# A change to a kernel

A Trainium2 kernel in Tile. Each change is traced through the code before it is run; then its result is given, and at the end why.

## The inputs

From the reference program:

~~~python
kernel_name = 'mk_recurrent_d1_jaxref_r8_9c4b99'
~~~

The reference program's inputs, by name, type and shape:

~~~text
L0_attn_u: float32 [2, 1024, 512]
L0_attn_Lambda_ri: float32 [64, 2]
L0_attn_p_ri: float32 [64, 2]
L0_attn_q_ri: float32 [64, 2]
L0_attn_Vc_ri: float32 [64, 64, 2]
L0_attn_Ct_ri: float32 [1, 64, 2]
L0_attn_Bp: float32 [64, 1]
L0_attn_D: float32 [1]
L0_attn_log_step: float32 [1]
L0_ffn_w1: float32 [1376, 512]
L0_ffn_w3: float32 [1376, 512]
L0_ffn_w2: float32 [512, 1376]
L0_ffn_lora_A1: float32 [16, 512]
L0_ffn_lora_B1: float32 [1376, 16]
L0_ffn_lora_A3: float32 [16, 512]
L0_ffn_lora_B3: float32 [1376, 16]
L0_ffn_lora_A2: float32 [16, 1376]
L0_ffn_lora_B2: float32 [512, 16]
~~~

## The kernel

This version passes the check below. Parts that the changes do not touch are left out, as marked.

~~~python
# ... lines 1 to 3 stand in the diff
import concourse.bass as bass
import concourse.tile as tile
from concourse import mybir
from concourse.masks import make_identity, make_upper_triangular
from concourse._compat import with_exitstack
F32 = mybir.dt.float32
I32 = mybir.dt.int32
AF = mybir.ActivationFunctionType
ALU = mybir.AluOpType
P = 128
DIM = 512
NDC = DIM // P
NST = 64
HID = 1376
NHC = (HID + P - 1) // P
R = 16
LORA_SCALE = 32.0 / 16.0
EPS = 1e-5
TB = 512
NTT = TB // P
NPAIR = NHC // 2
LAST = 2 * NPAIR
LASTR = HID - LAST * P
HALF = DIM // 2
JW = 2 * P
LSPLIT = 6 * P
A_AT = {1: 0, 2: 1, 3: 6, 4: 2, 5: 3, 6: 4, 7: 5}
B_AT = {1: 0, 2: 1, 3: 2, 4: 6, 5: 3, 6: 4, 7: 5}
PLACES = ((1, 0), (6, 3), (7, 5), (5, 6), (2, 8), (3, 9), (4, 11))
def newton_rsqrt(nc, pool, v, shape):
# ... lines 34 to 38 left out
    for _ in range(3):
        nc.vector.tensor_tensor(t, y, y, ALU.mult)
        nc.vector.scalar_tensor_tensor(t, t, -0.5, v, ALU.mult, ALU.mult)
        nc.vector.scalar_tensor_tensor(y, t, 1.5, y, ALU.add, ALU.mult)
    return y
def exp_neg(nc, pool, x, times):
    magic = 1.5 * 2.0**23
    n = pool.tile([P, 1], F32, tag="ex_n", name="ex_n")
    nx = pool.tile([P, 1], F32, tag="ex_x", name="ex_x")
    r = pool.tile([P, 1], F32, tag="ex_r", name="ex_r")
# ... lines 49 to 69 stand in the diff
    ctx: ExitStack,
    tc: tile.TileContext,
    x: bass.AP,
    s4_par: bass.AP,
    vcT: bass.AP,
    bp: bass.AP,
    w1T: bass.AP,
    w3T: bass.AP,
    w2T: bass.AP,
# ... lines 79 to 82 left out
    a2: bass.AP,
    b2T: bass.AP,
    half_row: bass.AP,
    half_col: bass.AP,
    dft: bass.AP,
    out: bass.AP,
):
    nc = tc.nc
# ... lines 91 to 97 stand in the diff
        tc.tile_pool(name="dram", bufs=1, space=bass.MemoryType.DRAM)
    )
    small = ctx.enter_context(tc.tile_pool(name="small", bufs=2))
    psum = ctx.enter_context(
        tc.tile_pool(name="psum", bufs=1, space=bass.MemoryType.PSUM)
    )
    banks = {"x": 2, "y": 2, "w": 2, "aux": 2}
    def bank(tag):
        return psum.tile([P, 512], F32, tag=tag, name=tag, bufs=banks[tag])
    def aux():
        return bank("aux")
# ... lines 109 to 111 left out
    ident = const.tile([P, P], F32, name="ident")
    tri = const.tile([P, P], F32, name="tri")
    conv = const.tile([P, DIM], F32, name="conv")
    xpool = ctx.enter_context(tc.tile_pool(name="xpool", bufs=1))
    wpool = ctx.enter_context(tc.tile_pool(name="wpool", bufs=2))
    xr = xpool.tile([P, 3, NSB, 2, TB], F32, name="xr")
# ... lines 118 to 120 left out
    upool = up.enter_context(tc.tile_pool(name="upool", bufs=1))
    xt = upool.tile([P, 4, NSB, 2, TB], F32, name="xt")
    t_in = {
        i: tinpool.tile([P, 7, TB], F32, name=f"t_in{i}") for i in (6, 7, 4)
    }
    b12 = [
        upool.tile([P, 2, TB], F32, tag=tag, name=f"b12_{sb}")
        for sb, tag in enumerate(("u3_one", "u3_three"))
# ... lines 129 to 213 stand in the diff
            return t_in[j][:, n, :]
        s, k = {1: (0, 0), 2: (0, 1), 5: (1, 0), 3: (1, 1)}[j]
        return (xr[:, n] if n < 3 else xt[:, n - 3])[:, s, k, :]
    lora = {}
    def load_lora(srcs, queue):
        lora["d"] = const.tile([P, DIM], F32, tag="lo_d", name="lo_d")
        lora["h"] = const.tile([P, LSPLIT], F32, tag="lo_h", name="lo_h")
        for half, (lo, hi) in enumerate(((0, LSPLIT), (LSPLIT, HID))):
            for i, (d, h) in enumerate(srcs):
                rows = slice(32 * (len(srcs) * half + i), 32 * (len(srcs) * half + i) + R)
                queue.dma_start(out=lora["d"][rows, :], in_=d)
                queue.dma_start(out=lora["h"][rows, : hi - lo], in_=h[:, lo:hi])
    def lora_factors(group, n, lo, width):
        half = int(lo >= LSPLIT)
        rows = slice(32 * (n * half + group), 32 * (n * half + group) + R)
        lo -= half * LSPLIT
        return lora["d"][rows, :], lora["h"][rows, lo : lo + width]
    def lora_product(ps, v, dc, lo, n, start=True):
# ... lines 232 to 240 left out
    def merge(to, ps):
        nc.vector.scalar_tensor_tensor(to, ps, LORA_SCALE, to, mult, add)
    def load_pair(c):
        w = wpool.tile([P, 8, 2, 2, P], F32, tag="w", name="w")
        for v, src in enumerate((w1T, w3T)):
            for half in range(2):
                slot = (1, 2, 0, 3)[2 * v + half]
                rows = src[half * HALF : (half + 1) * HALF, 2 * c * P : 2 * (c + 1) * P]
                nc.sync.dma_start(
                    out=w[:, slot].rearrange("p k m h -> p k (m h)"),
                    in_=rows.rearrange("(k p) h -> p k h", p=P),
                )
        return w
    def merge_pair(c, w, half, tag="aux"):
        ps = [bank(tag), bank(tag)]
        for k in range(2):
            for v in range(2):
# ... lines 258 to 273 stand in the diff
        s[j] = upool.tile([P, 7, P], F32, tag=f"s{j}", name=f"s{j}")
        first, second, op = {
            1: (a21, a22, add),
            2: (s.get(5), a11, sub),
            3: (a11, a21, sub),
            4: (a12, s.get(6), sub),
        }[name]
        nc.vector.tensor_tensor(s[j], first, second, op)
    def weight_operand(w, s, i, j):
        n = A_AT[i]
        if j in (1, 2, 4):
            k, m = {1: (0, 0), 2: (1, 0), 4: (1, 1)}[j]
# ... lines 286 to 297 stand in the diff
            for v in range(2):
                lora_product(
# ... lines 300 to 309 stand in the diff
        nc.vector.tensor_tensor(s[:, 2], a11, a21, sub)
        nc.vector.tensor_tensor(s[:, 3], a12, s[:, 1], sub)
        return [a11, a12, a22, *(s[:, i] for i in range(4))]
    w2 = {}
    def load_w2():
        load_lora(((b2T, a2),), nc.sync)
        w2["a"] = wpool.tile([P, 8, DIM], F32, tag="w", name="w2_a")
        w2["b"] = const.tile([P, 3, DIM], F32, tag="w2b", name="w2_b")
# ... lines 318 to 324 left out
    def w2_chunk(fc):
        return w2["a"][:, fc] if fc < 8 else w2["b"][: P if fc < LAST else LASTR, fc - 8]
    def merge_down(fc):
        rows = P if fc < LAST else LASTR
        ps = aux()
        d, h = lora_factors(0, 1, fc * P, rows)
        nc.tensor.matmul(
            ps[:rows, :],
            lhsT=h,
            rhs=d,
# ... lines 335 to 377 stand in the diff
                lhsT=s4["vc"][:, c, :, :].rearrange("m h n -> m (h n)"),
                rhs=s4["bp"],
# ... lines 380 to 407 stand in the diff
                lhsT=s4["res"][:, lc * P : (lc + 1) * P],
                rhs=s4["wv"].rearrange("p v c -> p (v c)"),
# ... lines 410 to 441 stand in the diff
            a_r, a_i = ar[:, lc : lc + 1], ai[:, lc : lc + 1]
# ... lines 443 to 454 stand in the diff
                e_r, e_i = edft[:, 0, lc, :], edft[:, 1, lc, :]
                z_r, z_i = zr[:, lc, :], zi[:, lc, :]
                for sign, z, e in (
                    ((0, z_r, e_r), (1, z_i, e_i)),
# ... lines 459 to 461 left out
                )[lc * t1 % 4]:
                    terms[sign].append((z, e))
            for sign, ps in enumerate((plus, minus)):
                for n, (z, e) in enumerate(terms[sign]):
                    nc.tensor.matmul(
                        ps[:, t1 * P : (t1 + 1) * P],
                        lhsT=z,
                        rhs=e,
# ... lines 470 to 481 stand in the diff
                ps,
                lhsT=lhsT,
                rhs=rhs,
                start=first and i == 0,
                stop=i == len(pairs) - 1,
                skip_group_check=True,
            )
    class Chain:
        def __init__(self, pairs, rows, keep, got):
            self.pairs, self.rows, self.keep, self.got = pairs, rows, keep, got
        def snapshot(self, o):
            t = self.keep(o)[: self.rows, :]
# ... lines 494 to 500 stand in the diff
            if i == 1:
                self.x = bank("x")[:rows, :]
            elif i == 7:
                self.y = bank("y")[:rows, :]
            to = self.w if i == 2 else self.y if i in (7, 4) else self.x
            product(to, self.pairs(i), i in (1, 7))
            if i == 1:
# ... lines 508 to 522 stand in the diff
                "j p t -> p j t"
            ),
            in_=g.rearrange("p (j t) -> p j t", j=NJ),
        )
    class Gate:
# ... lines 528 to 540 stand in the diff
        def pairs(i):
            n = B_AT[i]
            b = xr[:, n, sb] if n < 3 else xt[:, n - 3, sb]
# ... lines 544 to 551 stand in the diff
    def pair_chains(c, w, s, order):
        st = {}
        def at(name, o):
            key, n = (name + "_one", o - 11) if o < 20 else (name + "_three", o - 21)
            if key not in st:
                st[key] = upool.tile(
                    [P, 2, TB], F32, tag=key, name=key, bufs=2 if key == "ua_three" else 1
                )
            return st[key][:, n, :]
        def plus(o, to, a, b):
            (nc.vector if o < 20 else nc.gpsimd).tensor_tensor(to, a, b, add)
        def chain(j):
            gate = (
# ... lines 565 to 602 left out
    def conv_product(lhs, sb, tok):
        y = aux()
        for sc in range(NDC):
            nc.tensor.matmul(
                y[:, sc * P :],
                lhsT=lhs[sc // 2][:, sb, sc % 2, tok],
                rhs=conv[:, : DIM - sc * P],
                start=(sc == 0),
# ... lines 611 to 688 stand in the diff
                )
        else:
# ... lines 691 to 704 stand in the diff
            g_in[grp] = pool.tile([P, NHC, 2, JW], F32, tag="g2", name="g2", bufs=1)
        for lo in chunks:
            rows, hi = (P, lo + 2) if lo < LAST else (LASTR, NHC)
            nc.sync.dma_start(
                out=g_in[grp][:rows, lo:hi], in_=g_dram[grp, :rows, lo:hi]
            )
    def second_stage():
        tin.close()
        pool = second["pool"] = ctx.enter_context(
            tc.tile_pool(name="second", bufs=1, side="right", reuse_waits="tile")
        )
        b12 = second["b12"] = pool.tile([P, NSB, 2, TB], F32, name="b12_again")
# ... lines 717 to 720 left out
        wld = pool.tile([P, HALF], F32, name="wld")[:LASTR, :]
        pieces = ((w2["a"], 0, 4), (w2["b"], 4, 1))
        b11, b21, b12_, b22 = (
# ... lines 724 to 730 left out
        tw = [tw3[:, 0], tw3[:, 1], tw3[:, 2], tw1]
        cut = [[t[:, lo : lo + m] for _, lo, m in pieces] for t in tw]
        for to, one, other in (
            (0, b12_, b11),
            (1, b22, cut[0]),
# ... lines 736 to 743 stand in the diff
            [w2_chunk(k + 2 * c)[:, n * HALF : (n + 1) * HALF] for c in range(NPAIR)]
            for n in range(2)
            for k in range(2)
# ... lines 747 to 828 stand in the diff
    lp, lc, j = np.arange(P)[:, None], np.arange(NDC)[None, :], np.arange(P)
    l = 4 * lp + lc
    cos, sin = np.cos(np.pi * l / DIM), np.sin(np.pi * l / DIM)
    turn = 2.0 * np.pi * (l[:, :, None] * j % DIM) / DIM
    return {
        "half_row": np.concatenate([cos.T.ravel(), sin.T.ravel()])[None, :].astype(np.float32),
        "half_col": np.stack([cos, sin, cos / DIM, sin / DIM], axis=1).astype(np.float32),
        "dft": np.stack([np.cos(turn), np.sin(turn)], axis=1).astype(np.float32),
# ... lines 837 to 848 left out
    s4_par = np.concatenate(
        [
            np.concatenate([states, states], axis=0),
            np.broadcast_to(attn("log_step").reshape(1, 1), (P, 1)),
            np.broadcast_to(attn("D").reshape(1, 1), (P, 1)),
        ],
# ... lines 855 to 890 left out
~~~

## The check

Each version is built for the chip and then run in the instruction-level simulator with its race detector on. The run must end, and the outputs must be finite and agree with the reference within bounds. A version can fail by a data race, a semaphore race, a deadlock, NaN or inf, wrong values, a read of memory that it has not written, or a refusal by the build. The simulator fills memory that was never written with NaN and refuses most reads of bytes that still belong to an earlier tile. Tile gives a tile its slot at its first write; tiles of one tag take their slots in the order in which the code first writes them, while other ready work may be reordered; a deadlock over slots is found when the kernel is built. The race detector takes semaphore waits and drains, with what follows from them, as order. Queue order serves between TensorE's matmuls and transposes, except in the row-tile case below; on another engine it does not order a compute instruction's write after an earlier compute instruction's read, whatever the distance. It also counts as data races, when nothing orders them, two engines on one PSUM bank and 32-partition quadrant, reads included; two matmuls from different row tiles of one tiling mode into one bank and quadrant; and two Pool instructions in which different Q7 cores both read or both write the same 16 partitions, the cores being counted from each operand's start partition. A wait on an engine's compute instruction covers its earlier compute instructions. Most reads of SBUF or PSUM bytes last written under another tensor's name are refused, padding included.

## Change 1, to the kernel above

~~~diff
--- before.py
+++ after.py
@@ -1,3 +1,5 @@
+import heapq
+import itertools
 import math
 from collections import deque
 from contextlib import ExitStack
@@ -49,21 +51,31 @@
     p = pool.tile([P, 1], F32, tag="ex_p", name="ex_p")
     two_n = pool.tile([P, 1], I32, tag="ex_2n", name="ex_2n")
     nc.vector.tensor_scalar(nx, x, -1.0, None, ALU.mult)
+    yield
     nc.vector.tensor_scalar(n, nx, math.log2(math.e), magic, ALU.mult, ALU.add)
+    yield
     nc.vector.tensor_scalar(n, n, magic, None, ALU.subtract)
+    yield
     nc.vector.tensor_scalar(n, n, -126.0, 127.0, ALU.max, ALU.min)
+    yield
     nc.vector.scalar_tensor_tensor(r, n, -0.693359375, nx, ALU.mult, ALU.add)
+    yield
     nc.vector.scalar_tensor_tensor(r, n, 2.12194440e-4, r, ALU.mult, ALU.add)
+    yield
     nc.vector.tensor_scalar(
         p, r, 1.0 / math.factorial(8), 1.0 / math.factorial(7), ALU.mult, ALU.add
     )
+    yield
     for k in range(6, -1, -1):
         nc.vector.tensor_scalar(p, p, r, 1.0 / math.factorial(k), ALU.mult, ALU.add)
+        yield
     nc.vector.tensor_scalar(two_n, n, 127.0, 2.0**23, ALU.add, ALU.mult)
+    yield
     out = pool.tile([P, 1], F32, tag="ex_out", name="ex_out")
     nc.vector.scalar_tensor_tensor(
         out, p, times, two_n.bitcast(F32), ALU.mult, ALU.mult
     )
+    yield
     return out
 @with_exitstack
 def s4_gated_ffn(
@@ -91,7 +103,10 @@
     NB = x.shape[0] // TB
     NSB = NB // 2
     NJ = TB // JW
-    ctx.enter_context(tc.manual_schedule(engines={mybir.EngineType.PE}))
+    et = mybir.EngineType
+    ctx.enter_context(
+        tc.manual_schedule(engines={et.PE, et.DVE, et.Activation, et.Pool})
+    )
     add, sub, mult = ALU.add, ALU.subtract, ALU.mult
     const = ctx.enter_context(tc.tile_pool(name="const", bufs=1))
     dram = ctx.enter_context(
@@ -129,85 +144,89 @@
     ]
     def value(tag="s"):
         return upool.tile([P, TB], F32, tag=tag, name=tag, bufs={"s": 8, "c": 4}[tag])
-    last = {}
-    def late(*kinds):
-        stack = ExitStack()
-        for kind in kinds:
-            stack.enter_context(tc.issue_after(last[kind]))
-        return stack
+    events, now = [], [0.0]
+    def at(place, what):
+        heapq.heappush(events, (place, next(count), what))
+    def after(delay, what):
+        at(now[0] + delay, what)
+    count = itertools.count()
     def load_x(b):
+        room = (None, None, t_in[4], t_in[6])[b]
         tiles = []
         for tt in range(NTT):
-            t = value()
+            t = value() if room is None else room[:, tt, :]
             nc.sync.dma_start(out=t, in_=x[bass.ds(b * TB + tt * P, P), :])
             tiles.append(t)
         return tiles
-    def norm_parts(b, xt_in):
-        mv = small.tile([P, NTT, 2], F32, tag="mv", name="mv")
-        for tt in range(NTT):
+    norms = {}
+    def norm_stats(b, tiles):
+        if b not in norms:
+            norms[b] = small.tile([P, NTT, 2], F32, tag="mv", name="mv")
+        for tt in tiles:
             stats = small.tile([P, 6], F32, tag="stats", name="stats")
-            nc.vector.bn_stats(stats, xt_in[tt])
-            nc.vector.bn_aggr(mv[:, tt, :], stats)
+            nc.vector.bn_stats(stats, x_in[b][tt])
+            nc.vector.bn_aggr(norms[b][:, tt, :], stats)
+    def norm_root(b):
+        mv = norms[b]
         veps = small.tile([P, NTT], F32, tag="veps", name="veps")
         nc.vector.tensor_scalar(veps, mv[:, :, 1], EPS, None, add)
         rstd = newton_rsqrt(nc, small, veps, [P, NTT])
         shift = small.tile([P, NTT], F32, tag="shift", name="shift")
         nc.vector.scalar_tensor_tensor(shift, mv[:, :, 0], -1.0, rstd, mult, mult)
-        xn = []
-        for tt in range(NTT):
-            t = xt_in[tt]
+        norms[b] = (rstd, shift)
+    def normalize(b):
+        rstd, shift = norms[b]
+        for tt, t in enumerate(x_in[b]):
+            one = slice(tt, tt + 1)
             if tt % 2 == 0:
                 nc.scalar.activation(
-                    t, t, AF.Identity, bias=shift[:, tt : tt + 1], scale=rstd[:, tt : tt + 1]
+                    t, t, AF.Identity, bias=shift[:, one], scale=rstd[:, one]
                 )
             else:
-                nc.gpsimd.tensor_scalar(
-                    t, t, rstd[:, tt : tt + 1], shift[:, tt : tt + 1], mult, add
-                )
-            xn.append(t)
+                nc.gpsimd.tensor_scalar(t, t, rstd[:, one], shift[:, one], mult, add)
+    def transpose(b, tiles):
         sb, low = divmod(b, 2)
-        def part(tt):
+        for tt in tiles:
             ps = aux()
             for dc in range(NDC):
                 nc.tensor.transpose(
-                    ps[:, dc * P : (dc + 1) * P], xn[tt][:, dc * P : (dc + 1) * P], ident
+                    ps[:, dc * P : (dc + 1) * P],
+                    x_in[b][tt][:, dc * P : (dc + 1) * P],
+                    ident,
                 )
-            at = slice(tt * P, (tt + 1) * P)
+            at_ = slice(tt * P, (tt + 1) * P)
+            halves = ps.rearrange("p (c k t) -> p c k t", c=2, k=2)
             if low == 0:
-                nc.scalar.copy(
-                    xr[:, 0:2, sb, :, at], ps.rearrange("p (c k t) -> p c k t", c=2, k=2)
-                )
+                nc.scalar.copy(xr[:, 0:2, sb, :, at_], halves)
             else:
-                halves = ps.rearrange("p (c k t) -> p c k t", c=2, k=2)
-                nc.scalar.copy(b12[sb][:, :, at], halves[:, 0])
-                nc.scalar.copy(xr[:, 2, sb, :, at], halves[:, 1])
-        return [lambda tt=tt: part(tt) for tt in range(NTT)]
-    def outer_token_sums(sb):
+                nc.scalar.copy(b12[sb][:, :, at_], halves[:, 0])
+                nc.scalar.copy(xr[:, 2, sb, :, at_], halves[:, 1])
+    def outer_token_sum(sb, name):
         b11, b21, b22 = (xr[:, i, sb] for i in range(3))
         t = [xt[:, i, sb] for i in range(4)]
-        nc.vector.tensor_tensor(t[0], b12[sb], b11, sub)
-        nc.vector.tensor_tensor(t[1], b22, t[0], sub)
-        nc.vector.tensor_tensor(t[2], b22, b12[sb], sub)
-        nc.vector.tensor_tensor(t[3], b21, t[1], sub)
+        one, other = {
+            1: (b12[sb], b11),
+            2: (b22, t[0]),
+            3: (b22, b12[sb]),
+            4: (b21, t[1]),
+        }[name]
+        nc.vector.tensor_tensor(t[name - 1], one, other, sub)
     def spill():
         for sb in range(NSB):
             nc.sync.dma_start(out=b12_dram[:, sb], in_=b12[sb])
         nc.sync.dma_start(out=i12_dram, in_=xr[:, :, 1, 0, :])
-    def inner_token_sums(names):
-        for name in names:
-            for src, lo, n in ((xr, 0, 3), (xt, 3, 4)):
-                to = {i: t[:, lo : lo + n, :] for i, t in t_in.items()}
-                b11, b21, b12_, b22 = (
-                    src[:, :, s, k, :] for s in range(2) for k in range(2)
-                )
-                if name == 3:
-                    nc.vector.tensor_tensor(to[7], b22, b12_, sub)
-                elif name == 2:
-                    nc.vector.tensor_tensor(to[6], to[7], b11, add)
-                elif name == 4:
-                    nc.vector.tensor_tensor(to[4], b21, to[6], sub)
-                else:
-                    nc.vector.tensor_tensor(b12_, b12_, b11, sub)
+    def inner_token_sum(name, raw):
+        src, lo, n = (xr, 0, 3) if raw else (xt, 3, 4)
+        to = {i: t[:, lo : lo + n, :] for i, t in t_in.items()}
+        b11, b21, b12_, b22 = (src[:, :, s, k, :] for s in range(2) for k in range(2))
+        if name == 3:
+            nc.vector.tensor_tensor(to[7], b22, b12_, sub)
+        elif name == 2:
+            nc.vector.tensor_tensor(to[6], to[7], b11, add)
+        elif name == 4:
+            nc.vector.tensor_tensor(to[4], b21, to[6], sub)
+        else:
+            nc.vector.tensor_tensor(b12_, b12_, b11, sub)
     def token_operand(i, j):
         n = B_AT[i]
         if j in t_in:
@@ -258,16 +277,16 @@
                 n = slice(k * 2 * P, (k + 1) * 2 * P)
                 lora_product(ps[v][:, n], v, 2 * half + k, 2 * c * P, 2 * P, k == 0)
         for v in range(2):
-            slot = (1, 2, 0, 3)[2 * v + half]
-            merge(w[:, slot].rearrange("p k m h -> p (k m h)"), ps[v])
-    def outer_weight_sums(w):
+            to = w[:, (1, 2, 0, 3)[2 * v + half]].rearrange("p k m h -> p (k m h)")
+            after(1.6 + v, lambda to=to, v=v: merge(to, ps[v]))
+    def outer_weight_sums(w, names=(1, 2, 3, 4)):
         a21, a11, a12, a22, s1, s2, s3, s4_ = (
             w[:, i].rearrange("p k m h -> p (k m h)") for i in range(8)
         )
-        nc.vector.tensor_tensor(s1, a21, a22, add)
-        nc.vector.tensor_tensor(s2, s1, a11, sub)
-        nc.vector.tensor_tensor(s3, a11, a21, sub)
-        nc.vector.tensor_tensor(s4_, a12, s2, sub)
+        sums = {1: (s1, a21, a22, add), 2: (s2, s1, a11, sub), 3: (s3, a11, a21, sub)}
+        sums[4] = (s4_, a12, s2, sub)
+        for name in names:
+            nc.vector.tensor_tensor(*sums[name])
     def inner_weight_sum(w, s, name):
         a11, a12, a21, a22 = (w[:, 1:, k, m, :] for m in range(2) for k in range(2))
         j = {1: 5, 2: 6, 3: 7, 4: 3}[name]
@@ -286,12 +305,16 @@
             return w[:, 1 + n, k, m, :]
         return s[j][:, n, :]
     def load_last():
-        w = upool.tile([P, 2, NDC, LASTR], F32, tag="s3", name="w_last")
+        both = const.tile([P, 2, 2 * NDC * LASTR], F32, tag="w2b", name="last")
+        w, s = (
+            both[:, i].rearrange("p (a b h) -> p a b h", a=n, h=LASTR)
+            for i, n in enumerate((2, 4))
+        )
         for v, src in enumerate((w1T, w3T)):
             nc.sync.dma_start(
                 out=w[:, v], in_=src[:, LAST * P :].rearrange("(dc p) h -> p dc h", p=P)
             )
-        return w
+        return w, s
     def lora_last():
         ps = [bank("y"), bank("y")]
         for dc in range(NDC):
@@ -300,10 +323,9 @@
                     ps[v][:, dc * LASTR : (dc + 1) * LASTR], v, dc, LAST * P, LASTR
                 )
         return ps
-    def merge_last(w, ps):
+    def merge_last(w, s, ps):
         for v in range(2):
             merge(w[:, v].rearrange("p c h -> p (c h)"), ps[v][:, : NDC * LASTR])
-        s = upool.tile([P, 4, 2, LASTR], F32, tag="s7", name="s_last")
         a11, a12, a21, a22 = (w[:, v, 2 * k : 2 * k + 2] for v in range(2) for k in range(2))
         nc.vector.tensor_tensor(s[:, 0], a21, a22, add)
         nc.vector.tensor_tensor(s[:, 1], s[:, 0], a11, sub)
@@ -335,43 +357,60 @@
             start=True,
             stop=True,
         )
-        merge(w2_chunk(fc), ps[:rows, :])
+        after(1.6, lambda: merge(w2_chunk(fc), ps[:rows, :]))
     s4 = {}
     def s4_tile(shape, name, **kw):
         return upool.tile(shape, F32, name=name, **kw)
     def s4_loads():
         par = s4["par"] = s4_tile([P, 10], "par")
-        nc.gpsimd.dma_start(out=par, in_=s4_par)
+        nc.sync.dma_start(out=par, in_=s4_par)
         vc = s4["vc"] = s4_tile([NST, 2, 2, NST], "vc")
         for half in range(2):
-            nc.gpsimd.dma_start(out=vc[:, :, half, :], in_=vcT)
+            nc.sync.dma_start(out=vc[:, :, half, :], in_=vcT)
         bp_sb = s4["bp"] = s4_tile([NST, 1], "bp_sb")
-        nc.gpsimd.dma_start(out=bp_sb, in_=bp)
+        nc.sync.dma_start(out=bp_sb, in_=bp)
         hcol = s4["hcol"] = s4_tile([P, 4, NDC], "hcol")
-        nc.gpsimd.dma_start(out=hcol, in_=half_col)
+        nc.sync.dma_start(out=hcol, in_=half_col)
         s4["trig"] = const.tile([P, 3, DIM], F32, tag="w2b", name="trig")
-        nc.gpsimd.dma_start(
+        nc.sync.dma_start(
             out=s4["trig"][:, :2].rearrange("p a l -> p (a l)"),
             in_=half_row.to_broadcast([P, 2 * DIM]),
         )
+    def pause(n):
+        for _ in range(n):
+            yield
+    s4_held = []
+    def s4_bank():
+        s4_held.append(aux())
+        return s4_held[-1]
     def s4_resolvent():
         par, trig = s4["par"], s4["trig"]
         cos, sin, im = (trig[:, i, :] for i in range(3))
         lam_r, lam_i = par[:, 0:1], par[:, 1:2]
-        two_over_step = exp_neg(nc, upool, par[:, 8:9], 2.0)
+        two_over_step = yield from exp_neg(nc, upool, par[:, 8:9], 2.0)
         den = s4_tile([P, DIM], "den", tag="s4u")
         re, sq = cos, sin
         nc.vector.tensor_scalar(sq, sin, two_over_step, None, mult)
+        yield
         nc.vector.scalar_tensor_tensor(im, cos, lam_i, sq, mult, sub)
+        yield
         nc.vector.tensor_scalar(re, cos, lam_r, -1.0, mult, mult)
+        yield
         nc.vector.tensor_tensor(den, re, re, mult)
+        yield
         nc.vector.tensor_tensor(sq, im, im, mult)
+        yield
         nc.vector.tensor_tensor(den, den, sq, add)
-        nc.vector.reciprocal(den, den)
+        yield
+        for n in range(NDC):
+            nc.vector.reciprocal(den[:, n * P : (n + 1) * P], den[:, n * P : (n + 1) * P])
+            yield
         res = den
         nc.vector.tensor_tensor(res[:NST, :], re[:NST, :], den[:NST, :], mult)
+        yield
         nc.vector.tensor_tensor(res[NST:, :], im[NST:, :], den[NST:, :], mult)
-        pb = aux()
+        yield
+        pb = s4_bank()
         for c in range(2):
             nc.tensor.matmul(
                 pb[:, c : c + 1],
@@ -380,28 +419,40 @@
                 start=True,
                 stop=True,
             )
+        yield from pause(3)
         y = s4_tile([P, 2, 2], "y")
         nc.vector.tensor_copy(y[:, :, 0], pb[:, 0:2])
+        s4_held.clear()
+        yield
         nc.vector.tensor_copy(y[:, :, 1], par[:, 6:8])
+        yield
         v = s4_tile([P, 2, 2, 2], "v4")
         tmp = s4_tile([P, 2], "vtmp")
         for i in range(2):
             xr_, xi = par[:, 2 + 2 * i : 3 + 2 * i], par[:, 3 + 2 * i : 4 + 2 * i]
             nc.vector.tensor_scalar(tmp, y[:, 1, :], xi, None, mult)
+            yield
             nc.vector.scalar_tensor_tensor(v[:, i, :, 0], y[:, 0, :], xr_, tmp, mult, add)
+            yield
             nc.vector.tensor_scalar(tmp, y[:, 0, :], xi, None, mult)
+            yield
             nc.vector.scalar_tensor_tensor(v[:, i, :, 1], y[:, 1, :], xr_, tmp, mult, sub)
+            yield
         v4 = v.rearrange("p a b c -> p (a b) c")
         wv = s4_tile([P, 4, 2], "wv")
         nc.vector.tensor_copy(wv[:NST], v4[:NST])
+        yield
         nc.vector.tensor_scalar(wv[NST:, :, 0], v4[NST:, :, 1], -1.0, None, mult)
+        yield
         nc.vector.tensor_copy(wv[NST:, :, 1], v4[NST:, :, 0])
+        yield
         s4["res"], s4["wv"] = res, wv
+        yield from pause(8)
     def s4_roots():
         hcol = s4["hcol"]
         edft = s4["edft"] = const.tile([P, 3, NDC, P], F32, tag="w2b", name="edft")
-        nc.gpsimd.dma_start(out=edft[:, :2], in_=dft)
-        ps = aux()
+        nc.sync.dma_start(out=edft[:, :2], in_=dft)
+        ps = s4_bank()
         for lc in range(NDC):
             nc.tensor.matmul(
                 ps[:, lc * 8 : (lc + 1) * 8],
@@ -410,32 +461,40 @@
                 start=True,
                 stop=True,
             )
+        yield from pause(3)
         k = s4_tile([P, NDC, 8], "k")
         nc.vector.tensor_copy(k.rearrange("p c v -> p (c v)"), ps[:, : NDC * 8])
+        s4_held.clear()
+        yield
         k00r, k00i, k01r, k01i, k10r, k10i, k11r, k11i = (k[:, :, i] for i in range(8))
         cos, sin, cos_l, sin_l = (hcol[:, i, :] for i in range(4))
         def op(name, a, b, o):
             t = s4_tile([P, NDC], name)
             nc.vector.tensor_tensor(t, a, b, o)
+            yield
             return t
         mul = mult
-        dr = op("dr", k11r, cos, mul)
+        dr = yield from op("dr", k11r, cos, mul)
         nc.vector.tensor_scalar(dr, dr, 1.0, None, add)
-        di = op("di", k11i, cos, mul)
-        nr = op("nr", k10r, cos, mul)
-        ni = op("ni", k10i, cos, mul)
-        d2 = op("d2", op("t0", dr, dr, mul), op("t1", di, di, mul), add)
+        yield
+        di = yield from op("di", k11i, cos, mul)
+        nr = yield from op("nr", k10r, cos, mul)
+        ni = yield from op("ni", k10i, cos, mul)
+        d2 = yield from op("d2", (yield from op("t0", dr, dr, mul)), (yield from op("t1", di, di, mul)), add)
         nc.vector.reciprocal(d2, d2)
-        qr = op("qr", op("t2", nr, dr, mul), op("t3", ni, di, mul), add)
-        qi = op("qi", op("t4", ni, dr, mul), op("t5", nr, di, mul), sub)
+        yield
+        qr = yield from op("qr", (yield from op("t2", nr, dr, mul)), (yield from op("t3", ni, di, mul)), add)
+        qi = yield from op("qi", (yield from op("t4", ni, dr, mul)), (yield from op("t5", nr, di, mul)), sub)
         nc.vector.tensor_tensor(qr, qr, d2, mul)
+        yield
         nc.vector.tensor_tensor(qi, qi, d2, mul)
-        mr = op("mr", op("t6", k01r, qr, mul), op("t7", k01i, qi, mul), sub)
-        mi = op("mi", op("t8", k01r, qi, mul), op("t9", k01i, qr, mul), add)
-        er = op("er", k00r, mr, sub)
-        ei = op("ei", k00i, mi, sub)
-        ar = op("ar", op("u0", er, cos_l, mul), op("u1", ei, sin_l, mul), sub)
-        ai = op("ai", op("u2", er, sin_l, mul), op("u3_", ei, cos_l, mul), add)
+        yield
+        mr = yield from op("mr", (yield from op("t6", k01r, qr, mul)), (yield from op("t7", k01i, qi, mul)), sub)
+        mi = yield from op("mi", (yield from op("t8", k01r, qi, mul)), (yield from op("t9", k01i, qr, mul)), add)
+        er = yield from op("er", k00r, mr, sub)
+        ei = yield from op("ei", k00i, mi, sub)
+        ar = yield from op("ar", (yield from op("u0", er, cos_l, mul)), (yield from op("u1", ei, sin_l, mul)), sub)
+        ai = yield from op("ai", (yield from op("u2", er, sin_l, mul)), (yield from op("u3_", ei, cos_l, mul)), add)
         z = (edft[:, 2], s4_tile([P, NDC, P], "zi", tag="s4u"))
         for lc in range(NDC):
             e_r, e_i = edft[:, 0, lc, :], edft[:, 1, lc, :]
@@ -443,12 +502,15 @@
             for i, (f, g, o) in enumerate(((a_i, a_r, add), (a_r, a_i, sub))):
                 tz = s4_tile([P, P], "tz")
                 nc.vector.tensor_scalar(tz, e_i, f, None, mul)
+                yield
                 nc.vector.scalar_tensor_tensor(z[i][:, lc, :], e_r, g, tz, mul, o)
+                yield
         s4["z"] = z
+        yield from pause(8)
     def s4_matrix():
         edft = s4["edft"]
         zr, zi = s4["z"]
-        plus, minus = aux(), aux()
+        plus, minus = s4_bank(), s4_bank()
         for t1 in range(NDC):
             terms = {0: [], 1: []}
             for lc in range(NDC):
@@ -470,12 +532,19 @@
                         start=n == 0,
                         stop=n == len(terms[sign]) - 1,
                     )
+            yield
+        yield from pause(3)
         nc.vector.tensor_copy(conv, minus)
+        yield
         nc.vector.tensor_tensor(conv, plus, conv, sub)
+        s4_held.clear()
+        yield
         nc.vector.tensor_tensor(conv[:, :P], conv[:, :P], tri, mult)
+        yield
         nc.vector.scalar_tensor_tensor(
             conv[:, :P], ident, s4["par"][:, 9:10], conv[:, :P], mult, add
         )
+        yield
     def product(ps, pairs, first):
         for i, (lhsT, rhs) in enumerate(pairs):
             nc.tensor.matmul(
@@ -494,7 +563,7 @@
             nc.scalar.copy(t, self.x)
             return t
         def total(self, o, t):
-            last["dve"] = nc.vector.tensor_tensor(t, t, self.y, add).ins
+            nc.vector.tensor_tensor(t, t, self.y, add)
             self.got(o, t)
         def step(self, i):
             rows = self.rows
@@ -508,15 +577,16 @@
                 self.w = bank("w")[:rows, :]
                 nc.scalar.copy(self.w, self.x)
             elif i == 2:
-                self.got(11, self.w)
+                after(1.2, lambda: self.got(11, self.w))
             elif i == 6:
                 self.s2 = self.snapshot(21)
             elif i == 5:
-                self.total(22, self.snapshot(22))
+                s4_ = self.snapshot(22)
+                after(2.1, lambda: self.total(22, s4_))
             elif i == 3:
-                self.got(12, self.x)
+                after(1.2, lambda: self.got(12, self.x))
             elif i == 4:
-                self.total(21, self.s2)
+                after(1.2, lambda: self.total(21, self.s2))
     def store_g(g, rows, chunk, sb, low):
         nc.sync.dma_start(
             out=g_dram[sb * NJ : (sb + 1) * NJ, :rows, chunk, low, :].rearrange(
@@ -528,13 +598,20 @@
         def __init__(self, rows, chunk, sb):
             self.rows, self.chunk, self.sb, self.c = rows, chunk, sb, {}
         def put(self, o, c, src=None):
+            if o < 20:
+                after(0.7, lambda: self.silu(o, c, src))
+            else:
+                self.c[o] = c
+                self.pair_up()
+        def silu(self, o, c, src):
+            nc.scalar.activation(c, c if src is None else src, AF.Silu)
             self.c[o] = c
-            if o in (11, 12):
-                nc.scalar.activation(c, c if src is None else src, AF.Silu)
+            self.pair_up()
+        def pair_up(self):
             for low, (one, three) in enumerate(((11, 21), (12, 22))):
-                if o in (one, three) and one in self.c and three in self.c:
-                    g = self.c[three]
-                    last["pool"] = nc.gpsimd.tensor_tensor(g, self.c[one], g, mult).ins
+                if one in self.c and three in self.c:
+                    g, act = self.c.pop(three), self.c.pop(one)
+                    nc.gpsimd.tensor_tensor(g, act, g, mult)
                     store_g(g, self.rows, self.chunk, self.sb, low)
     def last_chain(ab, sb):
         a, gate = ab, Gate(LASTR, LAST, sb)
@@ -544,8 +621,7 @@
             return [(a[A_AT[i]][:, k, :], b[:, k, :]) for k in range(2)]
         def got(o, c):
             if o < 20:
-                t = value("c")[:LASTR, :]
-                gate.put(o, t, c)
+                gate.put(o, value("c")[:LASTR, :], c)
             else:
                 gate.put(o, c)
         return Chain(pairs, LASTR, lambda o: value(), got)
@@ -611,78 +687,119 @@
                 stop=(sc == NDC - 1),
             )
         return y
-    events = []
-    def at(place, what):
-        events.append((place, len(events), what))
-    def add_chain(n, ch):
-        for i, p in PLACES:
-            at(7 * n + p, lambda i=i: ch.step(i))
-    x_in = [load_x(0)]
+    def add_chain(n, ch, places=PLACES):
+        made = []
+        def step(i):
+            if not made:
+                made.append(ch())
+            made[0].step(i)
+        for i, p in places:
+            at(7 * n + p, lambda i=i: step(i))
+    x_in = {0: load_x(0)}
     warm = const.tile([P, 1], F32, name="warm")
     nc.gpsimd.memset(warm, 0.0)
+    load_lora(((a1, b1T), (a3, b3T)), nc.scalar)
     nc.scalar.activation(warm, warm, AF.Silu)
-    load_lora(((a1, b1T), (a3, b3T)), nc.scalar)
-    w_last = load_last()
-    x_in.append(load_x(1))
+    x_in[1] = load_x(1)
     make_identity(nc, ident)
     make_upper_triangular(nc, tri, 1.0, diag=True)
-    ps_last = lora_last()
-    for part in norm_parts(0, x_in[0]):
-        part()
+    w_last, s_last = load_last()
     w_pair, s_pair = {0: load_pair(0)}, {c: {} for c in range(NPAIR)}
-    ab_last = merge_last(w_last, ps_last)
-    for part in norm_parts(1, x_in[1]):
-        part()
-    outer_token_sums(0)
+    x_in[2], x_in[3] = load_x(2), load_x(3)
+    w_pair[1] = load_pair(1)
+    for b in range(2):
+        norm_stats(b, range(NTT))
+        norm_root(b)
+        normalize(b)
+        if b == 0:
+            ps_last = lora_last()
+        transpose(b, range(NTT))
+    ab_last = merge_last(w_last, s_last, ps_last)
     merge_pair(0, w_pair[0], 0, "w")
     merge_pair(0, w_pair[0], 1)
-    for sb in range(NSB):
-        add_chain(sb, last_chain(ab_last, sb))
+    def pair_chain(c, n):
+        def make():
+            if c not in pairs_made:
+                pairs_made[c] = pair_chains(c, w_pair[c], s_pair[c], orders[c])
+            return pairs_made[c][n]
+        return make
+    pairs_made, orders = {}, {}
+    for c in range(NPAIR):
+        orders[c] = (1, 2, 6, 7, 5, 3, 4)
+    orders[0] = (1, 2, 3, 6, 7, 5, 4)
+    orders[NPAIR - 1] = (1, 2, 6, 7, 4, 5, 3)
+    early = dict(PLACES)
+    add_chain(0, lambda: last_chain(ab_last, 0), {**early, 2: 2}.items())
+    add_chain(1, pair_chain(0, 0), {**early, 1: -6, 2: -4.5}.items())
+    add_chain(2, pair_chain(0, 1))
+    add_chain(3, lambda: last_chain(ab_last, 1))
+    for n in range(2, 7):
+        add_chain(n + 2, pair_chain(0, n))
+    for name in (1, 2, 3, 4):
+        at(0.5, lambda name=name: outer_token_sum(0, name))
+        at(3.2, lambda name=name: outer_weight_sums(w_pair[0], (name,)))
+        at(18.6 + 0.3 * name, lambda name=name: outer_token_sum(1, name))
+    at(20.1, spill)
+    at(4.4, lambda: norm_stats(2, range(4)))
+    at(5.4, lambda: norm_stats(3, range(2)))
+    at(8.3, lambda: norm_stats(3, range(2, 4)))
     for b in (2, 3):
-        def block(b=b):
-            parts[b] = norm_parts(b, load_x(b))
-        parts = {}
-        at(4 * (b - 2) - 1, block)
-        for tt in range(NTT):
-            at(4 * (b - 2) + tt, lambda b=b, tt=tt: parts[b][tt]())
-    at(4, lambda: outer_weight_sums(w_pair[0]))
-    at(8, lambda: outer_token_sums(1))
-    at(8, spill)
-    at(9, lambda: w_pair.update({1: load_pair(1)}))
-    at(12, lambda: inner_token_sums((3, 2, 4)))
-    at(18.5, lambda: inner_token_sums((1,)))
-    for name, when in ((1, 12), (2, 12), (4, 20), (3, 20)):
+        at(8.5, lambda b=b: norm_root(b))
+        at(9.5 + b, lambda b=b: normalize(b))
+        for i in range(2):
+            at(10.5 + 2 * b + i, lambda b=b, i=i: transpose(b, range(2 * i, 2 * i + 2)))
+    for name, when in ((1, 12.7), (2, 13.7), (4, 14.7), (3, 33.3)):
         at(when, lambda name=name: inner_weight_sum(w_pair[0], s_pair[0], name))
-    first = 2 * 7
+    for name, raw, when in (
+        (3, True, 20.3),
+        (3, False, 21.4),
+        (2, True, 22.6),
+        (2, False, 24.6),
+        (4, True, 26.6),
+        (4, False, 29.6),
+        (1, True, 34.6),
+        (1, False, 36.6),
+    ):
+        at(when, lambda name=name, raw=raw: inner_token_sum(name, raw))
+    s4_work = itertools.chain.from_iterable(
+        f() for f in (s4_resolvent, s4_roots, s4_matrix)
+    )
+    free = []
+    def s4_step():
+        if not any(lo <= now[0] <= hi for lo, hi in free):
+            next(s4_work, None)
+    def s4_give_way():
+        while s4_held:
+            next(s4_work)
     for c in range(NPAIR):
-        order = (
-            (1, 2, 3, 6, 7, 5, 4)
-            if c == 0
-            else (1, 2, 6, 7, 4, 5, 3)
-            if c == NPAIR - 1
-            else (1, 2, 6, 7, 5, 3, 4)
-        )
-        t0 = first + 49 * c
-        def begin(c=c, order=order, t0=t0):
-            chains = pair_chains(c, w_pair[c], s_pair[c], order)
-            pending.update({(c, n): ch for n, ch in enumerate(chains)})
-        pending = {}
-        at(t0 - 0.5, begin)
-        for n in range(7):
-            for i, p in PLACES:
-                at(t0 + 7 * n + p, lambda c=c, n=n, i=i: pending[c, n].step(i))
+        t0 = 14 + 49 * c
+        def ready(j):
+            n = orders[c].index(j)
+            return 7 * (n + (2 if c == 0 and n > 1 else 0)) + (0 if c == 0 else t0) + 18.3 - 7 * (
+                c > 0
+            )
         if c + 1 < NPAIR:
             nx = c + 1
             def step(what, *args, nx=nx):
                 return lambda: what(nx, w_pair[nx], *args)
             if c > 0:
                 at(t0 + 5, lambda nx=nx: w_pair.update({nx: load_pair(nx)}))
-            at(t0 + 14.5, step(merge_pair, 0))
-            at(t0 + 18.5, step(merge_pair, 1))
-            at(t0 + 22.5, lambda nx=nx: outer_weight_sums(w_pair[nx]))
-            last5 = t0 + 7 * order.index(5) + 11.5
-            last3 = t0 + 7 * order.index(3) + 11.5
-            for name, when in ((3, t0 + 40.5), (1, last5), (2, last5), (4, max(last3, last5))):
+            t1 = t0 + (24 if c == 0 else 12)
+            free.append((t1 + 0.4, t1 + 7))
+            at(t1 + 0.4, s4_give_way)
+            at(t1 + 0.5, step(merge_pair, 0))
+            at(t1 + 4.5, step(merge_pair, 1))
+            for name in (1, 2, 3, 4):
+                at(
+                    t1 + 7.4 + name,
+                    lambda nx=nx, name=name: outer_weight_sums(w_pair[nx], (name,)),
+                )
+            for name, when in (
+                (3, ready(7)),
+                (1, ready(5)),
+                (2, ready(5) + 1),
+                (4, max(ready(3), ready(5) + 2)),
+            ):
                 at(
                     when,
                     lambda nx=nx, name=name: inner_weight_sum(w_pair[nx], s_pair[nx], name),
@@ -691,14 +808,11 @@
             at(t0 + 5, load_w2)
             for fc in range(NHC):
                 at(t0 + 13.5 + 2 * fc, lambda fc=fc: merge_down(fc))
-        if 1 <= c <= 3:
-            def s4_part(what):
-                with late("dve", "pool"):
-                    what()
-            if c == 1:
-                at(t0 + 0.5, lambda: s4_part(s4_loads))
-            what = (s4_resolvent, s4_roots, s4_matrix)[c - 1]
-            at(t0 + 8.5, lambda what=what: s4_part(what))
+        if c == 0:
+            at(t0 + 40, s4_loads)
+        elif c < 4:
+            for n in range(49):
+                at(t0 + n + 0.6, s4_step)
     g_in, second = {}, {}
     def load_g(pool, grp, chunks):
         if grp not in g_in:
@@ -736,8 +850,10 @@
             (2, b22, b12_),
             (3, b21, cut[1]),
         ):
-            for a, b, c in zip(cut[to], one, other):
-                nc.vector.tensor_tensor(a, b, c, sub)
+            for n, abc in enumerate(zip(cut[to], one, other)):
+                after(
+                    1.5 + 2 * to + n, lambda abc=abc: nc.vector.tensor_tensor(*abc, sub)
+                )
         wl = [w2_chunk(LAST)[:, n * HALF : (n + 1) * HALF] for n in range(2)]
         nc.vector.tensor_tensor(wld, wl[0], wl[1], sub)
         second["w"] = [
@@ -747,82 +863,98 @@
         ]
         second["tw"] = [[t[:, c] for c in range(NPAIR)] for t in tw]
         second["wl"] = [*wl, wld]
-    at(first + 49 * (NPAIR - 1) + 41, second_stage)
-    for _, _, what in sorted(events, key=lambda e: e[:2]):
+    at(14 + 49 * (NPAIR - 1) + 41, second_stage)
+    while events:
+        now[0], _, what = heapq.heappop(events)
         what()
     nc.sync.dma_start(out=xr[:, :, 1, 0, :], in_=i12_dram)
     up.close()
     work = ctx.enter_context(tc.tile_pool(name="work2", bufs=2, reuse_waits="tile"))
     b11, b21, b12_, b22 = second["w"]
     tw, (wl0, wl1, wld) = second["tw"], second["wl"]
-    def finish(o, y, b, tt):
-        row = b * TB + tt * P
-        o, src = o
-        xin = work.tile([P, DIM], F32, tag="xin", name="xin", bufs=4)
-        nc.sync.dma_start(out=xin, in_=x[bass.ds(row, P), :])
-        if src is None:
-            nc.scalar.activation(o, o, AF.Silu)
-        else:
-            nc.scalar.activation(o[:, :HALF], o[:, :HALF], AF.Silu)
-            nc.scalar.activation(o[:, HALF:], src, AF.Silu)
-        nc.vector.tensor_tensor(o, o, y, mult)
-        nc.gpsimd.tensor_tensor(o, o, xin, add)
-        nc.sync.dma_start(out=out[bass.ds(row, P), :], in_=o)
-    lhs = [[xr[:, 0], xr[:, 1]], [second["b12"], xr[:, 2]]]
-    for grp in range(NSB * NJ):
-        sb, jj = divmod(grp, NJ)
-        if grp > 0:
-            pool = second["pool"] if grp % 2 == 0 else work
-            load_g(pool, grp, range(0, NHC, 2))
+    def group_sums(grp):
         g = g_in[grp]
         s = work.tile([P, 4, NPAIR, JW], F32, tag="s2", name="s2", bufs=2)
         a11, a12, a21, a22 = (
             g[:, k:LAST:2, m, :] for m in range(2) for k in range(2)
         )
-        nc.vector.tensor_tensor(s[:, 0], a21, a22, add)
-        nc.vector.tensor_tensor(s[:, 1], s[:, 0], a11, sub)
-        nc.vector.tensor_tensor(s[:, 2], a11, a21, sub)
-        nc.vector.tensor_tensor(s[:, 3], a12, s[:, 1], sub)
-        gl = g[:LASTR, LAST]
-        for j in range(JW // P):
-            tt = jj * (JW // P) + j
-            tok, cut = slice(tt * P, (tt + 1) * P), slice(j * P, (j + 1) * P)
-            xb = bank("x")[:, :HALF]
-            wy = bank("y")
-            wb, yb = wy[:, :HALF], wy[:, HALF:]
-            def mul(ps, a, b, start=False, more=()):
-                product(
-                    ps, [(a[:, c, cut], b[c]) for c in range(NPAIR)] + list(more), start
-                )
-            def snapshot(name):
-                t = work.tile([P, HALF], F32, tag=name, name=name, bufs=2)
-                nc.scalar.copy(t, xb)
-                return t
-            def total(to, t, ps):
-                nc.vector.tensor_tensor(to, t, ps, add)
-            o0, o1 = (work.tile([P, DIM], F32, tag="o", name="o", bufs=6) for _ in range(2))
-            y = [None, None]
-            if grp == 0 and j == 0:
-                y[0] = conv_product(lhs[0], sb, tok)
-            mul(xb, a11, b11, True)
-            s1 = snapshot("z1")
-            mul(wb, a12, b21, True, [(gl[:, 0, cut], wl0)])
-            total(o0[:, :HALF], s1, wb)
-            mul(xb, s[:, 1], tw[1])
-            s2 = snapshot("z2")
-            mul(yb, s[:, 2], tw[2], True, [(gl[:, 1, cut], wl1)])
-            mul(xb, s[:, 0], tw[0])
-            s4_ = snapshot("z4")
-            total(o1[:, HALF:], s4_, yb)
-            if y[0] is None:
-                y[0] = conv_product(lhs[0], sb, tok)
-            mul(xb, s[:, 3], b22, False, [(gl[:, 0, cut], wl1)])
-            if y[1] is None:
-                y[1] = conv_product(lhs[1], sb, tok)
-            finish((o0, xb), y[0], 2 * sb, tt)
-            mul(yb, a22, tw[3], False, [(gl[:, 1, cut], wld)])
-            total(o1[:, :HALF], s2, yb)
-            finish((o1, None), y[1], 2 * sb + 1, tt)
+        parts = [
+            lambda n=n, a=a, b=b, op=op: nc.vector.tensor_tensor(s[:, n], a, b, op)
+            for n, a, b, op in (
+                (0, a21, a22, add),
+                (1, s[:, 0], a11, sub),
+                (2, a11, a21, sub),
+                (3, a12, s[:, 1], sub),
+            )
+        ]
+        return (a11, a12, a22, s, g[:LASTR, LAST]), deque(parts)
+    def unit(grp, j, read, parts):
+        sb, jj = divmod(grp, NJ)
+        a11, a12, a22, s, gl = read
+        tt = jj * (JW // P) + j
+        tok, cut = slice(tt * P, (tt + 1) * P), slice(j * P, (j + 1) * P)
+        xb = bank("x")[:, :HALF]
+        wy = bank("y")
+        wb, yb = wy[:, :HALF], wy[:, HALF:]
+        o0, o1 = (work.tile([P, DIM], F32, tag="o", name="o", bufs=6) for _ in range(2))
+        xin = [work.tile([P, DIM], F32, tag="xin", name="xin", bufs=4) for _ in range(2)]
+        rows = [bass.ds((2 * sb + h) * TB + tt * P, P) for h in range(2)]
+        for h in range(2):
+            nc.sync.dma_start(out=xin[h], in_=x[rows[h], :])
+        def mul(ps, a, b, start=False, more=()):
+            product(
+                ps, [(a[:, c, cut], b[c]) for c in range(NPAIR)] + list(more), start
+            )
+            if parts:
+                parts.popleft()()
+        def snapshot(name):
+            t = work.tile([P, HALF], F32, tag=name, name=name, bufs=2)
+            nc.scalar.copy(t, xb)
+            return t
+        def silu(to, src):
+            nc.scalar.activation(to, src, AF.Silu)
+        def result(o, y, h):
+            nc.vector.tensor_tensor(o, o, y, mult)
+            nc.gpsimd.tensor_tensor(o, o, xin[h], add)
+            nc.sync.dma_start(out=out[rows[h], :], in_=o)
+        first = grp == 0 and j == 0
+        if first:
+            y0 = conv_product(lhs[0], sb, tok)
+        mul(xb, a11, b11, True)
+        s1 = snapshot("z1")
+        mul(wb, a12, b21, True, [(gl[:, 0, cut], wl0)])
+        nc.vector.tensor_tensor(o0[:, :HALF], s1, wb, add)
+        mul(xb, s[:, 1], tw[1])
+        s2 = snapshot("z2")
+        silu(o0[:, :HALF], o0[:, :HALF])
+        mul(yb, s[:, 2], tw[2], True, [(gl[:, 1, cut], wl1)])
+        mul(xb, s[:, 0], tw[0])
+        s4_ = snapshot("z4")
+        nc.vector.tensor_tensor(o1[:, HALF:], s4_, yb, add)
+        if not first:
+            y0 = conv_product(lhs[0], sb, tok)
+        mul(xb, s[:, 3], b22, False, [(gl[:, 0, cut], wl1)])
+        silu(o0[:, HALF:], xb)
+        y1 = conv_product(lhs[1], sb, tok)
+        result(o0, y0, 0)
+        mul(yb, a22, tw[3], False, [(gl[:, 1, cut], wld)])
+        nc.vector.tensor_tensor(o1[:, :HALF], s2, yb, add)
+        silu(o1, o1)
+        result(o1, y1, 1)
+    lhs = [[xr[:, 0], xr[:, 1]], [second["b12"], xr[:, 2]]]
+    read, parts = group_sums(0)
+    while parts:
+        parts.popleft()()
+    for grp in range(NSB * NJ):
+        ahead = grp + 1 < NSB * NJ
+        if ahead:
+            pool = second["pool"] if grp % 2 else work
+            load_g(pool, grp + 1, range(0, NHC, 2))
+        unit(grp, 0, read, deque())
+        if ahead:
+            following, parts = group_sums(grp + 1)
+        unit(grp, 1, read, parts)
+        read = following
 _OUT = ((2, 1024, 512), "float32")
 def _tables():
     import numpy as np
~~~

### Trace

1. Hunks in diff order.
- Imports: `heapq` and `itertools`.
- `exp_neg`, `s4_resolvent`, `s4_roots` and `s4_matrix` become generators that yield between instructions.
- `manual_schedule` now covers PE, DVE, Activation and Pool.
- `events` becomes a heap, with `at`, `after` and `now`.
- `load_x` puts blocks 2 and 3 in `t_in[4]` and `t_in[6]`. Norm, transpose and token sums are split into pieces.
- The merges of LoRA products in `merge_pair` are delayed by `after(1.6 + v, ...)`, the one in `merge_down` by `after(1.6, ...)`.
- The last weight block moves to `const`, tag `w2b`.
- S4 loads move to `nc.sync`, and the S4 banks are held in `s4_held`.
- `Chain` and `Gate` delay `got`, `total` and `silu`.
- The event list is rewritten: `add_chain`, `pair_chain`, `orders`, and the loop over `c`.
- `s4_step` is spread over `c` = 1..3.
- The second stage becomes `group_sums` and `unit`.

2. Constants: NHC = 11, NPAIR = 5, LAST = 10, LASTR = 1376 - 1280 = 96. Each pair `c` covers two of the hidden chunks 0..9, and chunk 10 belongs to `last_chain`.

3. Is the `t_in` reuse safe? `room[:, tt, :]` is [P, 512] for tt = 0..3 of 7, which matches DIM. The transposes of block 2 stand at 14.5 and 15.5, those of block 3 at 16.5 and 17.5. The first overwrites are `inner_token_sum(2, ...)` at 22.6 for `t_in[6]` and `(4, ...)` at 26.6 for `t_in[4]`. `t_in[7]`, written at 20.3, holds no x block. Every x read is issued before the write over it, and Tile tracks that order.

4. Does the `w2b` tile fit and rotate? `last` is 2 * 2 * 4 * 96 = 1536 floats, the same as `trig` with 3 * 512. `both[:, 0]` splits into (2, 4, 96) and `both[:, 1]` into (4, 2, 96), 768 floats each. The last `last_chain` runs at slot 3 and its final step is at 21 + 11 = 32. `s4_loads` stands at 14 + 40 = 54, so `trig` can take the slot.

5. Can the PSUM tags lock up? The prelude calls `merge_pair(0, w_pair[0], 0, "w")`, which fills both `w` banks; they are released by DVE merges at 1.6 and 2.6. Chain 0 copies to its `w` bank on Activation at place 0, so Activation waits for the 1.6 merge. DVE before that has only the outer token sums at 0.5, whose inputs come from earlier copies. The 2.6 merge needs only earlier PE work. No cycle forms. For `x`, chain 0 ends near 10.9 and chain 2 starts at 14; chain 1 ends near 17.2 and chain 3 starts at 21.

6. Do the S4 steps finish? Counted yields: `exp_neg` 16; resolvent, with it, 52; roots 59; matrix 11; together 122 on the printed lines. Each of `c` = 1..3 offers 49 steps, less n = 12..18 inside its window (t0 + 12.4 to t0 + 19), so 42 each and 126 in all. That is enough, and `s4_give_way` only adds more.

7. Is the merge before its reader at the start? `now[0]` is 0.0 in the prelude, so the merges of `v` = 0 stand at 1.6. `add_chain(1, pair_chain(0, 0), {**early, 1: -6, 2: -4.5}.items())` puts step 1 at 7 - 6 = 1. There j = 1, i = 1, `A_AT[1]` = 0, and `weight_operand` selects `w[:, 1, 0, 0, :]`. Slot 1 is `(1, 2, 0, 3)[0]`, that is v = 0, half 0. Assuming the left-out pair code passes this operand straight through, the matmul is issued before the merge and sees W1 without its LoRA part. That gives finite errors in pair 0, whose size depends on the drawn LoRA factors.

8. Who issues the chains of pairs 1 to 4? The old loop had `for n in range(7):`, `for i, p in PLACES:` and `at(t0 + 7 * n + p, lambda c=c, n=n, i=i: pending[c, n].step(i))` for every `c`, along with `begin`. All of these are removed. The new calls are `add_chain(0, ...)`, `add_chain(1, pair_chain(0, 0), ...)`, `add_chain(2, pair_chain(0, 1))`, `add_chain(3, ...)`, and `for n in range(2, 7): add_chain(n + 2, pair_chain(0, n))`. Each call of `pair_chain` has first argument 0.

9. Could the new `for c in range(NPAIR)` loop add them elsewhere? For c = 0 it issues `merge_pair` for pair 1, the weight sums and `s4_loads`. For c = 1 it issues `load_pair(2)`, its merges and sums, and `s4_step`. For c = 4 it issues `load_w2` and `merge_down`. None calls `add_chain` or a chain's `step`. The hunks here run on from one another except for two context lines, a closing bracket and `else:`, so no line is hidden in the loop. `pair_chain(c, n)` for c = 1..4 is never made; `orders[c]` serves only `ready`.

10. What does that leave unwritten? On the printed lines `g_dram` is written by `store_g`, reached only from `Gate.pair_up`, which only chains feed. The gates made are those of pair 0 and of the two `last_chain`s. Chunks 0, 1 and 10 are written; chunks 2..9 of every group are not.

11. Who reads them? `load_g(pool, grp + 1, range(0, NHC, 2))` takes lo = 0, 2, 4, 6, 8, 10. At lo = 2 it issues `in_=g_dram[grp, :rows, 2:4]` with rows = 128. Those DRAM bytes have no writer in this program. Group 0 reads the same chunks: `group_sums(0)` takes `g[:, k:LAST:2, m, :]`, which spans chunks 0..9. The sums and the `b11`, `b21` products would carry the fill into every output.

12. Second stage, briefly: `group_sums(0)` is drained before the first `unit`. Later groups have four parts, popped by the first four of seven `mul` calls: parts 0 and 1 before the multiply that reads `s[:, 1]`, but all for the following group, so the current `s` is already complete.

13. Forecast: the missing chains of pairs 1..4 hold on every schedule, and the first `load_g` of chunks 2..9 reads DRAM that was never written. The NaN fill would also reach the outputs, but the read comes before it. The early matmul of step 7 would only give finite errors. No slot cycle was found that would stop the build earlier. The expected first failure is a read of unwritten memory.

Verdict before the run: it reads memory that it has not written, or goes out of bounds (chance of passing: 3 in 100).

### Result

The version produced NaN or inf.

~~~text
NonfiniteError: g_dram_68 has 131072 nan elements, 100%
~~~

## Trying a fix

Steps 8 to 11 found it: no chain of pairs 1 to 4 is issued. The 131072 NaN elements of `g_dram_68` equal one two-chunk `load_g` block, 128 * 2 * 2 * 256. Step 7's early matmul is mended too, by moving it past the merges at 1.6.

~~~diff
--- before.py
+++ after.py
@@ -731,9 +731,12 @@
     early = dict(PLACES)
     add_chain(0, lambda: last_chain(ab_last, 0), {**early, 2: 2}.items())
-    add_chain(1, pair_chain(0, 0), {**early, 1: -6, 2: -4.5}.items())
+    add_chain(1, pair_chain(0, 0), {**early, 1: -5.3, 2: -4.5}.items())
     add_chain(2, pair_chain(0, 1))
     add_chain(3, lambda: last_chain(ab_last, 1))
     for n in range(2, 7):
         add_chain(n + 2, pair_chain(0, n))
+    for c in range(1, NPAIR):
+        for n in range(7):
+            add_chain(7 * c + n + 2, pair_chain(c, n))
     for name in (1, 2, 3, 4):
         at(0.5, lambda name=name: outer_token_sum(0, name))
~~~

Slots 9 to 36 start pair `c` at 14 + 49 * c, the `t0` of the loop over `c`, so chunks 2 to 9 gain writers. Pair 0's first step, now at 1.7, follows the merges at 1.6. The new risk is a slot deadlock or race among the 28 added chains, S4 work and delayed totals, likely through left-out lines of `pair_chains`; the printed places fit together, so a pass is more likely than not. Chance of passing: 77 in 100.

The patched version passed the check.

The run confirms that with the chains of pairs 1 to 4 issued the version passes; it was not run on a chip. The added loop cures the fault, putting each of pairs 1 to 4 back at its old `t0`. The move of pair 0's first step from 1 to 1.7 gives up that earlier place, and no run tested it alone. The forecast's fit with `pair_chains` rested on left-out lines.

## Why change 1 failed

The rule, that the simulator fills memory never written with NaN, comes from the check; the missing writer comes from the code. Before the change, `pending[c, n].step(i)` ran for every `c`, so each of chunks 0 to 9 had its chains and its stores before it was loaded. A chip would be harmed too: eight of eleven hidden chunks would be whatever DRAM held.

The trace in hindsight. Steps 8 to 11 decided it, and the run bears them out. The kind named in step 13 and in the verdict, a read of unwritten memory, is not the kind reported, which is NaN or inf. Step 10 rests partly on the left-out part of `pair_chains`, where a gate is likely built; step 7 names its own assumption about left-out lines.

The patched version also removes the second fault that step 7 names, if its assumption about left-out lines holds: the chain's first step at 1.7 now comes after the merges at 1.6 and still before its step 2 at 2.5. That the early step alone would give values outside the bounds was not run.

To carry over. When a nested loop that issues work is replaced by calls of a helper, list every index pair the old loop covered and find each in the new calls, then check that every DRAM slab loaded later still has a store.
